# A change to a kernel

A Trainium2 kernel in raw Bass. Each change is traced through the code before it is run; then its result is given, and at the end why.

## The inputs

From the reference program:

~~~python
kernel_name = 'mk_prb_d1_jaxref_r8_7af6af'
~~~

The reference program's inputs, by name, type and shape:

~~~text
L0_attn_x: float32 [1, 2048, 256]
L0_attn_Wq: float32 [256, 256]
L0_attn_Wk: float32 [256, 64]
L0_attn_Wv: float32 [256, 64]
L0_attn_Wo: float32 [256, 256]
L0_attn_head_scales: float32 [8]
L0_ffn_W_syn: float32 [1024, 256]
L0_ffn_b_syn: float32 [1024]
L0_ffn_W_out: float32 [256, 1024]
L0_ffn_b_out: float32 [256]
L0_ffn_gamma: float32 [256]
L0_ffn_beta: float32 [256]
~~~

## The kernel

This version passes the check below. Parts that the changes do not touch are left out, as marked.

~~~python
from contextlib import ExitStack
import concourse.bass as bass
from concourse import mybir
F32 = mybir.dt.float32
F32R = mybir.dt.float32r
ALU = mybir.AluOpType
ACT = mybir.ActivationFunctionType
AX = mybir.AxisListType
P = 128
T, C = 2048, 256
H, G, D = 8, 2, 32
HG = H // G
HALF = D // 2
CHUNK = 512
NCH = T // CHUNK
NT = T // P
TPC = CHUNK // P
KC = C // P
N = 1024
NN = N // P
KTOP = max(1, int(N * (1.0 - 0.9)))
TOP_ROUNDS = (KTOP + 7) // 8
QKV = (H + 2 * G) * D
QK = (H + G) * D
STK = 3 * D
SROWS = STK + 2
GROWS = 5
ATT_SCALE = float(D) ** -0.5
LN_EPS = 1e-5
HI_ROW = 64
MASKED = -1e30
def build_plan():
    def side_units(item):
        k, a = item[0], item[1:]
        if k == "prep":
            return [(("xT",) + a, 150, 350, True), (("qkv",) + a, 1300, 2600, True),
                    (("qT", a[0], 0), 300, 600, True), (("qT", a[0], 1), 300, 600, False),
                    (("kT",) + a, 250, 600, False)]
        if k == "geo":
            return []
        if k == "max":
            t = a[0]
            return [(("S",) + a + (p,), 230, 130 + (CHUNK if p < t // TPC else (t % TPC + 1) * P), False)
                    for p in range(t // TPC + 1)]
        if k == "mrow":
            return [(("mT",) + a, 250, 1300, True)]
        if k == "quant":
            return [(("wsum",) + a, 100, 6000, True)] + [(("wT", a[0], i), 300, 600, True) for i in range(4)]
        if k == "ffn_up":
            return [(("xsT",) + a, 150, 800, True), (("z", a[0], 0), 1100, 600, True), (("z", a[0], 1), 1100, 28000, False)]
        if k == "ffn_down":
            return [(("hT", a[0], 0), 300, 1200, True), (("hT", a[0], 1), 300, 1200, False), (("fo",) + a, 1800, 1500, True)]
        if k == "oproj":
            return [(("o",) + a, 900, 400, False)]
        return []
    side = []
    for c in range(NCH):
        side += [("load", c)] if c == 0 else []
        side += [("prep", t) for t in range(TPC * c, TPC * c + TPC)]
        side += [("geo", c)]
        for t in range(TPC * c, TPC * c + TPC):
            side += [("max", t, h) for h in range(H)] + [("mx", t)]
        side += [("mrow", c), ("chunk_ready", c)]
    side += [("quant", 0), ("quant", 1)]
    for t in range(NT):
        side += [("ffn_up", t), ("ffn_down", t)]
    attention = []
    for c in range(NCH):
        for g in range(G):
            for kind in range(2):
                js = TPC * (c + 1)
                steps = []
                for j in range(js):
                    ncol = CHUNK - max(0, j - TPC * c) * P
                    pv = 470 * ncol // CHUNK * 2
                    s = 430 * ncol // CHUNK
                    steps.append(([("score", c, g, kind, j, 0), s], [("score", c, g, kind, j, 1), s],
                                  [("values", c, g, kind, j), pv], [("sums", c, g, kind, j), pv]))
                out = [steps[0][0], steps[0][1]]
                for j in range(js):
                    if j + 1 < js:
                        out += [steps[j + 1][0], steps[j][2], steps[j + 1][1], steps[j][3]]
                    else:
                        out += [steps[j][2], steps[j][3]]
                out += [[("epilogue", c, g, kind), 0]]
                attention += out
        attention += [[("attended", c), 0]]
    plan, units = [], {}
    pe, dve = 0.0, 0.0
    freed = [0.0, 0.0]
    ready = set()
    ai = 0
    si = 0
    pending = []
    late = []
    need = {0: 0, 1: 1, 2: 2, 3: 3}
    while ai < len(attention) or si < len(side) or pending or late:
        if not pending:
            if late and (late[0][0] <= pe or ai >= len(attention)):
                item = late.pop(0)[1]
                plan.append(item)
                pending = side_units(item)
            elif si < len(side):
                item = side[si]
                si += 1
                plan.append(item)
                if item[0] == "chunk_ready":
                    ready.add(item[1])
                pending = side_units(item)
                if not pending:
                    if item[0] == "geo":
                        dve += 7000
                    continue
        can_attend = ai < len(attention) and attention[ai][0][1] in ready
        if pending:
            name, pe_ns, dve_ns, after = pending[0]
            n = len(units)
            at = max(freed[n % 2], dve if after else 0.0)
            if at <= pe or not can_attend:
                units[name] = n
                plan.append(("unit",) + name)
                pe = max(pe, at) + pe_ns
                dve = max(dve, pe + 100) + dve_ns
                freed[n % 2] = dve
                pending.pop(0)
                continue
        if not can_attend:
            continue
        item, ns = attention[ai]
        ai += 1
        plan.append(item)
        pe += ns
        if item[0] == "epilogue":
            dve = max(dve, pe) + 1300
        if item[0] == "attended":
            late += [(pe + 12000, ("oproj", t)) for t in range(TPC * item[1], TPC * item[1] + TPC)]
    return plan, units
def attention_and_ternary_ffn(nc, x, Wq, Wk, Wv, Wo, head_scales, W_syn, b_syn, W_out, b_out, gamma, beta,
                              cos_table, sin_table, dirs_table, out):
    plan, unit = build_plan()
    order = {item: i for i, item in enumerate(plan)}
    ffn_last = {t: order[("unit", "fo", t)] > order[("unit", "o", t)] for t in range(NT)}
    score_index = {it: n for n, it in enumerate(i for i in plan if i[0] == "score")}
    pv_index = {it[1:]: n for n, it in enumerate(i for i in plan if i[0] == "sums")}
# ... lines 145 to 147 left out
    with ctx:
        def sb(name, shape, dt=F32):
            return ctx.enter_context(nc.sbuf_tensor(name, shape, dt))
        def pb(name, shape):
            return ctx.enter_context(nc.psum_tensor(name, shape, F32))
        def sem(name):
            return ctx.enter_context(nc.semaphore(name))
        res = sb("res", [P, NT, C])
        xn = sb("xn", [P, NT, C])
        w_qkv = sb("w_qkv", [P, KC, QKV])
        w_o = sb("w_o", [P, G, C])
        cos = sb("cos", [P, NT, D])
        sin = sb("sin", [P, NT, D])
        dirs = sb("dirs", [P, H, 3])
        all_scales = sb("all_scales", [P, H])
        scale_h = sb("scale_h", [P, G])
        q_nat = sb("q_nat", [P, H, STK], F32R)
        k_nat = sb("k_nat", [P, G, STK], F32R)
        geo_prod = sb("geo_prod", [P, 2, H, 3])
        geo_nat = sb("geo_nat", [P, 2, H])
        q_stack = sb("q_stack", [SROWS, 2, H, CHUNK], F32R)
        k_stack = sb("k_stack", [SROWS, G, T], F32R)
        q_geo = sb("q_geo", [P, 2, G, CHUNK], F32R)
        k_geo = sb("k_geo", [P, G, T], F32R)
        head_rows = sb("head_rows", [HI_ROW + 1, 2, CHUNK])
        geo_row = head_rows[0:H]
        b_up = head_rows[HI_ROW:HI_ROW + 1].rearrange("p a n -> p (a n)")
        geo_split = sb("geo_split", [32 + H, 2, CHUNK], F32R)
        geo_hi, geo_lo = geo_split[0:H], geo_split[32:32 + H]
        run_max = sb("run_max", [H, CHUNK])
        run_min = sb("run_min", [H, CHUNK])
# ... lines 179 to 184 left out
        ones = sb("ones", [P, P])
        probs = sb("probs", [P, 2, HG, CHUNK])
# ... lines 187 to 195 left out
        stats = sb("stats", [P, 6])
# ... lines 197 to 211 left out
        z, work = z_work[:, 0], z_work[:, 1]
        rot_a, rot_b = z[:, 0:QK], z[:, QK:2 * QK]
        qk = z[:, 2 * QK:3 * QK]
        xnT = work[:, 0:C].rearrange("p (k t) -> p k t", k=KC)
        w_raw = z_work[:].rearrange("p a n -> p (a n)")
        top8 = sb("top8", [P, TOP_ROUNDS, 8])
        h_split = sb("h_split", [P, 2, NN, P], F32R)
        h_hi, h_lo = h_split[:, 0], h_split[:, 1]
# ... lines 220 to 224 left out
        side = pb("side", [P, 2, CHUNK])
        scores = pb("scores", [P, 2, 2, CHUNK])
        acc = pb("acc", [P, 2, CHUNK])
        x_in = [sem(f"x_in{c}") for c in range(NCH)]
        w_in = sem("w_in")
# ... lines 230 to 234 left out
        side_full = sem("side_full")
        side_free = [sem("side_free0"), sem("side_free1")]
        var_ready = sem("var_ready")
# ... lines 238 to 245 left out
        score_full = sem("score_full")
        probs_ready = sem("probs_ready")
        probs_used = sem("probs_used")
        acc_full = sem("acc_full")
        raw_ready = sem("raw_ready")
        raw_free = sem("raw_free")
        mixed_ready = sem("mixed_ready")
        quant_ready = sem("quant_ready")
        hidden_ready = sem("hidden_ready")
        xb_ready = sem("xb_ready")
        y_ready = sem("y_ready")
        ffn_added = sem("ffn_added")
        stored = sem("stored")
        block = ctx.enter_context(nc.Block())
        def consumed(eng, n):
            eng.wait_ge(side_free[n % 2], n // 2 + 1)
        def bank(name):
            return side[:, unit[name] % 2]
        x_rows = x.rearrange("o (c i p) d -> c p (o i) d", p=P, i=TPC)
        out_rows = out.rearrange("o (t p) d -> t p (o d)", p=P)
        N_W_IN = 16 * 12
        N_CONSTS = 10
        @block.sync
        def _(sp):
            sp.dma_start(res[:, 0:TPC], x_rows[0]).then_inc(x_in[0], 16)
            for w, at in ((Wq, 0), (Wk, H * D), (Wv, QK)):
                sp.dma_start(w_qkv[:, :, at:at + w.shape[1]],
                             w.rearrange("(k p) n -> p k n", p=P)).then_inc(w_in, 16)
            sp.dma_start(cos[:], cos_table.rearrange("(t p) d -> p t d", p=P)).then_inc(w_in, 16)
            sp.dma_start(sin[:], sin_table.rearrange("(t p) d -> p t d", p=P)).then_inc(w_in, 16)
            sp.dma_start(dirs[:], dirs_table.rearrange("(o h) i -> o h i", o=1).broadcast_to([P, H, 3])).then_inc(w_in, 16)
            for c in range(1, NCH):
                sp.dma_start(res[:, TPC * c:TPC * c + TPC], x_rows[c]).then_inc(x_in[c], 16)
            sp.dma_start(w_o[:], Wo.rearrange("(g p) n -> p g n", p=P)).then_inc(w_in, 16)
            for t_, v_ in ((all_scales, head_scales), (b_down, b_out), (gam, gamma), (bet, beta)):
                sp.dma_start(t_[:], v_.rearrange("(o n) -> o n", o=1).broadcast_to([P, v_.shape[0]])).then_inc(w_in, 16)
            sp.dma_start(b_up, b_syn.rearrange("(o n) -> o n", o=1)).then_inc(w_in, 16)
            for item in plan:
                k = item[0]
                if k == "geo":
                    c = item[1]
                    b, cols = c % 2, slice(CHUNK * c, CHUNK * c + CHUNK)
                    sp.wait_ge(geo_ready, c + 1)
                    if c >= 2:
                        sp.wait_ge(acc_full, 2 * G * (c - 1))
                    for g in range(G):
                        hs_ = slice(HG * g, HG * g + HG)
                        for r, src in enumerate((geo_hi[hs_, 0], geo_lo[hs_, 0], geo_hi[hs_, 0])):
                            sp.dma_start(k_geo[r:r + 97:32, g, cols].bitcast(F32), src.bitcast(F32)).then_inc(geo_in[c], 16)
                        for r, src in enumerate((geo_hi[hs_, 1], geo_hi[hs_, 1], geo_lo[hs_, 1],
                                                 gm_hi[hs_], gm_lo[hs_])):
                            sp.dma_start(q_geo[r:r + 97:32, b, g, :].bitcast(F32), src.bitcast(F32)).then_inc(geo_in[c], 16)
                if k == "chunk_ready":
                    c = item[1]
                    consumed(sp, unit[("mT", c)])
                    for r, src in enumerate((m_hi, m_lo)):
                        for h in range(H):
                            sp.dma_start(q_stack[STK + r:STK + r + 1, c % 2, h, :].bitcast(F32),
                                         src[h:h + 1, :].bitcast(F32)).then_inc(m_in[c], 16)
                if item == ("quant", 0):
                    sp.wait_ge(nat_ready, NT)
                    sp.dma_start(w_raw.rearrange("p (a n) -> p a n", a=NN),
                                 W_syn.rearrange("(a p) n -> p a n", p=P)).then_inc(up_in, 16)
                if item == ("quant", 1):
                    sp.wait_ge(side_free[unit[("wT", 0, 3)] % 2], unit[("wT", 0, 3)] // 2 + 1)
                    sp.dma_start(w_raw.rearrange("p (a n) -> p a n", a=KC),
                                 W_out.rearrange("(a p) n -> p a n", p=P)).then_inc(down_in, 16)
                if k == "unit" and item[1] in ("o", "fo"):
                    t = item[2]
                    if ffn_last[t] == (item[1] == "fo"):
                        if ffn_last[t]:
                            sp.wait_ge(ffn_added, t + 1)
                        else:
                            consumed(sp, unit[("o", t)])
                        sp.dma_start(out_rows[t], res[:, t]).then_inc(stored, 16)
            sp.wait_ge(stored, 16 * NT)
        @block.gpsimd
        def _(pool):
            steps = [0]
            def link(ins):
                steps[0] += 1
                ins.then_inc(pool_step, 1)
                pool.wait_ge(pool_step, steps[0])
            consts = [0]
            def constant(ins):
                consts[0] += 1
                ins.then_inc(const_ready, 1)
                pool.wait_ge(const_ready, consts[0])
# ... lines 334 to 345 left out
            constant(nc.gpsimd.memset(b_up_r[:].bitcast(F32), 0.0))
            for item in plan:
                k = item[0]
                if k == "prep" and item[1] % TPC == 0:
                    pool.wait_ge(var_ready, item[1] // TPC + 1)
                    nc.gpsimd.tensor_tensor(rstd[:], mean_var[:, :, 1], minus_half[:], ALU.pow).then_inc(rstd_ready, 1)
                if k == "epilogue":
                    c, g, kind = item[1:]
                    n = epi_index[item[1:]]
                    pool.wait_ge(raw_ready, 2 * (n + 1))
                    if n == 0:
                        pool.wait_ge(w_in, N_W_IN)
# ... lines 358 to 366 left out
                    else:
# ... lines 368 to 370 left out
                        link(nc.gpsimd.tensor_tensor(mixed[:, g], o_raw[:], mixed[:, g], ALU.add))
                        pool.nop().then_inc(raw_free, 1)
                        pool.nop().then_inc(mixed_ready, 1)
                if k == "unit" and item[1] == "xsT":
                    t = item[2]
                    if t >= 1:
                        pool.wait_ge(y_ready, t)
                    nc.gpsimd.tensor_tensor(xb[:], xn[:, t], b_down[:], ALU.add).then_inc(xb_ready, 1)
                if k == "unit" and item[1] == "fo":
                    t = item[2]
# ... lines 381 to 385 left out
                    if ffn_last[t]:
                        consumed(pool, unit[("o", t)])
                    nc.gpsimd.tensor_tensor(res[:, t], res[:, t], y[:], ALU.add).then_inc(ffn_added, 1)
        @block.scalar
        def _(act):
            for item in plan:
                if item[0] != "score":
                    continue
                c, g, kind, j, pair = item[1:]
                n = score_index[item]
                off = max(0, j - TPC * c) * P
                slot = pv_index[(c, g, kind, j)]
                act.wait_ge(score_full, n + 1)
                if pair == 0 and slot >= 2:
                    act.wait_ge(probs_used, slot - 1)
                nc.scalar.activation(probs[:, slot % 2, 2 * pair:2 * pair + 2, off:], scores[:, n % 2, :, off:], ACT.Exp,
                                     scale=ATT_SCALE if kind == 0 else 1.0).then_inc(probs_ready, 1)
        @block.vector
        def _(dve):
            steps = [0]
            def mark(ins):
                steps[0] += 1
                ins.then_inc(dve_step, 1)
            def settle():
                dve.wait_ge(dve_step, steps[0])
            def link(ins):
                mark(ins)
                settle()
            def filled(name):
                dve.wait_ge(side_full, unit[name] + 1)
                return side[:, unit[name] % 2]
            def free(ins, name):
                ins.then_inc(side_free[unit[name] % 2], 1)
            def row_stats(c):
                dve.wait_ge(x_in[c], 16)
                for i in range(TPC):
                    link(nc.vector.bn_stats(stats[:], res[:, TPC * c + i]))
                    link(nc.vector.bn_aggr(mean_var[:, i, :], stats[:]))
                nc.vector.tensor_scalar(mean_var[:, :, 1], mean_var[:, :, 1], LN_EPS, None, ALU.add).then_inc(var_ready, 1)
                dve.wait_ge(rstd_ready, c + 1)
                for i in range(TPC):
                    nc.vector.tensor_scalar(xn[:, TPC * c + i], res[:, TPC * c + i], mean_var[:, i, 0:1],
                                            rstd[:, i:i + 1], ALU.subtract, ALU.mult).then_inc(xn_ready, 1)
# ... lines 429 to 435 left out
            settle()
            for item in plan:
                k, a = item[0], item[1:]
                if k == "prep" and a[0] % TPC == 0:
                    row_stats(a[0] // TPC)
                if k == "unit" and a[0] == "xT":
                    pt = filled(a)
                    free(nc.vector.tensor_copy(xnT, pt[:, 0:C].rearrange("p (k t) -> p k t", k=KC)), a)
                if k == "unit" and a[0] == "qkv":
# ... lines 445 to 464 left out
                    mark(nc.vector.tensor_copy(q_nat[:, :, D:2 * D], q))
                    mark(nc.vector.tensor_copy(k_nat[:, :, 0:D], kk))
                    mark(nc.vector.tensor_copy(k_nat[:, :, 2 * D:], kk))
                    mark(nc.vector.tensor_tensor(geo_prod[:, 1], q[:, :, 0:3], dirs[:], ALU.mult))
                    for g in range(G):
                        hs_ = slice(HG * g, HG * g + HG)
                        mark(nc.vector.tensor_tensor(geo_prod[:, 0, hs_], kk[:, g:g + 1, 0:3].broadcast_to([P, HG, 3]),
# ... lines 472 to 474 left out
                    mark(nc.vector.tensor_tensor(k_nat[:, :, D:2 * D], kk, k_nat[:, :, 0:D].bitcast(F32), ALU.subtract))
                    nc.vector.tensor_reduce(geo_nat[:], geo_prod[:], AX.X, ALU.add).then_inc(nat_ready, 1)
                    settle()
                    dve.wait_ge(nat_ready, t + 1)
                if k == "unit" and a[0] == "qT":
                    t, half = a[1:]
                    c, col = t // TPC, t % TPC * P
                    pt = filled(a)
                    if half == 0 and t % TPC == 0 and c >= 2:
                        dve.wait_ge(acc_full, 2 * G * (c - 1))
                    free(nc.vector.tensor_copy(q_stack[0:STK, c % 2, 4 * half:4 * half + 4, col:col + P],
                                               pt[0:STK].rearrange("p (h t) -> p h t", t=P)), a)
                if k == "unit" and a[0] == "kT":
                    t = a[1]
                    col = t % TPC * P
# ... lines 490 to 547 left out
                    if not ffn_last[t]:
                        dve.wait_ge(ffn_added, t + 1)
                    free(nc.vector.tensor_tensor(res[:, t], pt[:, 0:C], res[:, t], ALU.add), a)
                if k == "quant":
                    m = a[0]
                    dve.wait_ge(up_in if m == 0 else down_in, 16)
                    if m == 1:
                        consumed(dve, unit[("wT", 0, 3)])
# ... lines 556 to 584 left out
                    link(nc.vector.tensor_scalar(xs_hi[:], pt3, w_scale[:, 0:1], None, ALU.mult))
                    free(nc.vector.scalar_tensor_tensor(xs_lo[:], pt3, w_scale[:, 0:1], xs_hi[:].bitcast(F32), ALU.mult,
                                                        ALU.subtract), a)
                if k == "unit" and a[0] == "z":
                    t, half = a[1:]
                    pt = filled(a)
                    free(nc.vector.tensor_scalar(z[:, CHUNK * half:CHUNK * half + CHUNK], pt, 0.0, None, ALU.max), a)
                    if half == 1:
                        for b in range(2):
                            consumed(dve, unit[("z", t, b)])
                        cur = z
                        for r in range(TOP_ROUNDS):
                            link(nc.vector.max(top8[:, r], cur))
                            if r < TOP_ROUNDS - 1:
                                link(nc.vector.match_replace(work, top8[:, r], cur, -1.0))
                            cur = work
                        last = (KTOP - 1) % 8
                        nc.vector.scalar_tensor_tensor(work, z, top8[:, TOP_ROUNDS - 1, last:last + 1], z,
                                                       ALU.is_ge, ALU.mult).then_inc(hidden_ready, 1)
                        dve.wait_ge(hidden_ready, t + 1)
                if k == "unit" and a[0] == "hT":
                    t, half = a[1:]
                    pt = filled(a).rearrange("p (a t) -> p a t", t=P)
# ... lines 608 to 623 left out
        def _(pe):
            pe.wait_ge(const_ready, N_CONSTS)
            pe.wait_ge(masks_ready, 1)
            for item in plan:
                k, a = item[0], item[1:]
                if k == "unit":
# ... lines 630 to 673 left out
                    if a[0] == "wsum":
                        pe.wait_ge(quant_ready, a[1] + 1)
                        last = nc.tensor.matmul(pt[:, 0:1], ones[:], w_abs[:], start=True, stop=True)
                    if a[0] == "wT":
                        m, i = a[1:]
                        consumed(pe, unit[("wsum", m)])
                        for q in range(4):
# ... lines 681 to 758 left out
                        last = nc.tensor.matmul(acc[D * h:D * h + D, 0 if k == "values" else 1, off:], lhs,
                                                probs[:, slot % 2, h, off:], start=first, stop=end)
# ... lines 761 to 765 left out
_INS = ["L0_attn_x", "L0_attn_Wq", "L0_attn_Wk", "L0_attn_Wv", "L0_attn_Wo", "L0_attn_head_scales", "L0_ffn_W_syn",
        "L0_ffn_b_syn", "L0_ffn_W_out", "L0_ffn_b_out", "L0_ffn_gamma", "L0_ffn_beta"]
_OUTS = [((1, T, C), "float32")]
def shape_tables():
    import numpy as np
    inv = np.float32(1.0) / np.float32(10000.0) ** (np.arange(0, D, 2, dtype=np.float32) / np.float32(D))
    f = np.arange(T, dtype=np.float32)[:, None] * inv[None, :].astype(np.float32)
    cos, sin = np.cos(f).astype(np.float32), np.sin(f).astype(np.float32)
    signs = np.array([[sx, sy, sz] for sx in (1.0, -1.0) for sy in (1.0, -1.0) for sz in (1.0, -1.0)], dtype=np.float32)
    return {"cos_table": np.concatenate([cos, cos], axis=1), "sin_table": np.concatenate([-sin, sin], axis=1),
            "dirs_table": (signs / np.sqrt(3.0)).astype(np.float32)}
def kernel(**inputs):
    import numpy as _np
    import concourse.bacc as _bacc
    from concourse import mybir as _mybir
    from concourse.bass_utils import run_bass_kernel_spmd as _run
    nc = _bacc.Bacc("TRN2", target_bir_lowering=False, num_devices=1)
    arrays, args = {}, []
    for name, a in [(n, inputs[n]) for n in _INS] + list(shape_tables().items()):
        a = _np.ascontiguousarray(a)
        arrays[f"in_{name}_dram"] = a
        args.append(nc.dram_tensor(f"in_{name}_dram", a.shape, _mybir.dt.from_np(a.dtype), kind="ExternalInput").ap())
    for i, (shape, dtype) in enumerate(_OUTS):
        dt = _mybir.dt.from_np(_np.dtype(dtype))
        args.append(nc.dram_tensor(f"out_{i}_dram", shape, dt, kind="ExternalOutput").ap())
    attention_and_ternary_ffn(nc, *args)
    r = _run(nc, [arrays], core_ids=[0])
    return r.results[0]["out_0_dram"]
~~~

## The check

Each version is built for the chip and then run in the instruction-level simulator with its race detector on. The run must end, and the outputs must be finite and agree with the reference within bounds. A version can fail by a data race, a semaphore race, a deadlock, NaN or inf, wrong values, a read of memory that it has not written, or a refusal by the build. The simulator fills memory that was never written with NaN and refuses most reads of bytes that still belong to an earlier tile. The race detector takes semaphore waits and drains, with what follows from them, as order. Queue order serves between TensorE's matmuls and transposes, except in the row-tile case below; on another engine it does not order a compute instruction's write after an earlier compute instruction's read, whatever the distance. It also counts as data races, when nothing orders them, two engines on one PSUM bank and 32-partition quadrant, reads included; two matmuls from different row tiles of one tiling mode into one bank and quadrant; and two Pool instructions in which different Q7 cores both read or both write the same 16 partitions, the cores being counted from each operand's start partition. A wait on an engine's compute instruction covers its earlier compute instructions. Most reads of SBUF or PSUM bytes last written under another tensor's name are refused, padding included.

## Change 1, to the kernel above

~~~diff
--- before.py
+++ after.py
@@ -20,6 +20,10 @@
 NN = N // P
 KTOP = max(1, int(N * (1.0 - 0.9)))
 TOP_ROUNDS = (KTOP + 7) // 8
+RANKS = 16
+FIRST_GUESS = 3.31
+STEP_1, STEP_2 = 250, 400
+AIM = KTOP - RANKS / 2 - 0.5
 QKV = (H + 2 * G) * D
 QK = (H + G) * D
 STK = 3 * D
@@ -30,113 +34,138 @@
 HI_ROW = 64
 MASKED = -1e30
 def build_plan():
+    def op(cols):
+        return 110 + 1.04 * cols
     def side_units(item):
         k, a = item[0], item[1:]
-        if k == "prep":
-            return [(("xT",) + a, 150, 350, True), (("qkv",) + a, 1300, 2600, True),
-                    (("qT", a[0], 0), 300, 600, True), (("qT", a[0], 1), 300, 600, False),
-                    (("kT",) + a, 250, 600, False)]
-        if k == "geo":
-            return []
+        if k == "xT":
+            return [(("xT",) + a, 150, "dve", op(C), True)]
+        if k == "qkv":
+            return [(("qkv",) + a, 1300, "dve", 3700, True)]
+        if k == "stacks":
+            return [(("qT", a[0], 0), 250, "act", 650, True), (("qT", a[0], 1), 250, "act", 650, True),
+                    (("kT",) + a, 250, "dve", 2 * op(C), True)]
         if k == "max":
             t = a[0]
-            return [(("S",) + a + (p,), 230, 130 + (CHUNK if p < t // TPC else (t % TPC + 1) * P), False)
+            return [(("S",) + a + (p,), 230, "dve", 50 + op(CHUNK if p < t // TPC else (t % TPC + 1) * P), False)
                     for p in range(t // TPC + 1)]
         if k == "mrow":
-            return [(("mT",) + a, 250, 1300, True)]
+            return [(("mT",) + a, 250, "dve", 1300, True)]
         if k == "quant":
-            return [(("wsum",) + a, 100, 6000, True)] + [(("wT", a[0], i), 300, 600, True) for i in range(4)]
-        if k == "ffn_up":
-            return [(("xsT",) + a, 150, 800, True), (("z", a[0], 0), 1100, 600, True), (("z", a[0], 1), 1100, 28000, False)]
-        if k == "ffn_down":
-            return [(("hT", a[0], 0), 300, 1200, True), (("hT", a[0], 1), 300, 1200, False), (("fo",) + a, 1800, 1500, True)]
+            return ([(("wsum",) + a, 100, "dve", 4500, True)]
+                    + [(("wT", a[0], i), 250, "dve", op(CHUNK), True) for i in range(4)])
+        if k == "up_xs":
+            return [(("xsT",) + a, 150, "dve", 2 * op(C), False)]
+        if k == "up_z":
+            return [(("z", a[0], 0), 1100, "act", 700, True), (("z", a[0], 1), 1100, "act", 700, False)]
+        if k == "keep":
+            return [(("found",) + a, 60, "dve", 1600, False)]
+        if k == "down_h":
+            return [(("hT", a[0], 0), 250, "dve", 2 * op(CHUNK), True), (("hT", a[0], 1), 250, "dve", 2 * op(CHUNK), False)]
+        if k == "down_o":
+            return [(("fo",) + a, 1750, "dve", 1100, True)]
         if k == "oproj":
-            return [(("o",) + a, 900, 400, False)]
+            return [(("o",) + a, 900, "dve", op(C), False)]
         return []
+    alone = {"stats": 2500, "geo": 8500, "mx": 200, "weigh": 4600, "select": 7600}
+    def up(t):
+        return [("up_xs", t), ("up_z", t)]
     side = []
     for c in range(NCH):
-        side += [("load", c)] if c == 0 else []
-        side += [("prep", t) for t in range(TPC * c, TPC * c + TPC)]
+        tiles = list(range(TPC * c, TPC * c + TPC))
+        side += [("stats", c), ("xT", tiles[0]), ("qkv", tiles[0])]
+        for t in tiles:
+            side += [("xT", t + 1)] * (t + 1 in tiles) + [("stacks", t)] + [("qkv", t + 1)] * (t + 1 in tiles)
         side += [("geo", c)]
-        for t in range(TPC * c, TPC * c + TPC):
+        for t in tiles:
             side += [("max", t, h) for h in range(H)] + [("mx", t)]
         side += [("mrow", c), ("chunk_ready", c)]
-    side += [("quant", 0), ("quant", 1)]
-    for t in range(NT):
-        side += [("ffn_up", t), ("ffn_down", t)]
+    for m in range(2):
+        side += [("weigh", m), ("quant", m)]
+    side += up(0) + up(1)
+    for t in range(NT + 1):
+        side += [("select", t)] * (t < NT)
+        side += [("keep", t - 1)] * (t > 0) + [("up_xs", t + 2)] * (t + 2 < NT)
+        side += [("down_h", t - 1)] * (t > 0) + [("up_z", t + 2)] * (t + 2 < NT) + [("down_o", t - 1)] * (t > 0)
     attention = []
     for c in range(NCH):
         for g in range(G):
             for kind in range(2):
                 js = TPC * (c + 1)
-                steps = []
-                for j in range(js):
-                    ncol = CHUNK - max(0, j - TPC * c) * P
-                    pv = 470 * ncol // CHUNK * 2
-                    s = 430 * ncol // CHUNK
-                    steps.append(([("score", c, g, kind, j, 0), s], [("score", c, g, kind, j, 1), s],
-                                  [("values", c, g, kind, j), pv], [("sums", c, g, kind, j), pv]))
-                out = [steps[0][0], steps[0][1]]
+                attention += [("score", c, g, kind, 0, 0), ("score", c, g, kind, 0, 1)]
                 for j in range(js):
                     if j + 1 < js:
-                        out += [steps[j + 1][0], steps[j][2], steps[j + 1][1], steps[j][3]]
+                        attention += [("score", c, g, kind, j + 1, 0), ("values", c, g, kind, j),
+                                      ("score", c, g, kind, j + 1, 1), ("sums", c, g, kind, j)]
                     else:
-                        out += [steps[j][2], steps[j][3]]
-                out += [[("epilogue", c, g, kind), 0]]
-                attention += out
-        attention += [[("attended", c), 0]]
+                        attention += [("values", c, g, kind, j), ("sums", c, g, kind, j)]
+                attention += [("epilogue", c, g, kind)]
+        attention += [("attended", c)]
     plan, units = [], {}
-    pe, dve = 0.0, 0.0
+    now = {"pe": 0.0, "dve": 0.0, "act": 0.0}
     freed = [0.0, 0.0]
-    ready = set()
-    ai = 0
-    si = 0
-    pending = []
-    late = []
-    need = {0: 0, 1: 1, 2: 2, 3: 3}
+    exp_done, pair_of = [], {}
+    ready, attended = set(), set()
+    ai = si = 0
+    pending, late = [], []
     while ai < len(attention) or si < len(side) or pending or late:
-        if not pending:
-            if late and (late[0][0] <= pe or ai >= len(attention)):
+        blocked = si < len(side) and side[si][0] == "stats" and side[si][1] >= 2 and side[si][1] - 2 not in attended
+        if not pending and not blocked and ((late and late[0][0] <= now["pe"]) or si < len(side) or (late and ai >= len(attention))):
+            if late and (late[0][0] <= now["pe"] or si >= len(side)):
                 item = late.pop(0)[1]
-                plan.append(item)
-                pending = side_units(item)
-            elif si < len(side):
+            else:
                 item = side[si]
                 si += 1
-                plan.append(item)
-                if item[0] == "chunk_ready":
-                    ready.add(item[1])
-                pending = side_units(item)
-                if not pending:
-                    if item[0] == "geo":
-                        dve += 7000
-                    continue
-        can_attend = ai < len(attention) and attention[ai][0][1] in ready
+            plan.append(item)
+            if item[0] == "chunk_ready":
+                ready.add(item[1])
+            if item[0] in alone:
+                now["dve"] += alone[item[0]]
+            pending = side_units(item)
+            if not pending:
+                continue
+        can_attend = ai < len(attention) and attention[ai][1] in ready
         if pending:
-            name, pe_ns, dve_ns, after = pending[0]
+            name, pe_ns, reader, ns, after = pending[0]
             n = len(units)
-            at = max(freed[n % 2], dve if after else 0.0)
-            if at <= pe or not can_attend:
+            at = max(freed[n % 2], now["dve"] if after else 0.0)
+            if at <= now["pe"] or not can_attend:
                 units[name] = n
                 plan.append(("unit",) + name)
-                pe = max(pe, at) + pe_ns
-                dve = max(dve, pe + 100) + dve_ns
-                freed[n % 2] = dve
+                now["pe"] = max(now["pe"], at) + pe_ns
+                now[reader] = max(now[reader], now["pe"] + 100) + ns
+                if name[0] == "z" and name[2] == 1:
+                    now["act"] += 3500
+                freed[n % 2] = now[reader]
                 pending.pop(0)
                 continue
         if not can_attend:
             continue
-        item, ns = attention[ai]
+        item = attention[ai]
         ai += 1
         plan.append(item)
-        pe += ns
+        if item[0] in ("score", "values", "sums"):
+            c, j = item[1], item[4]
+            share = 1 - max(0, j - TPC * c) / TPC
+        if item[0] == "score":
+            if len(exp_done) >= 2:
+                now["pe"] = max(now["pe"], exp_done[-2])
+            now["pe"] += 430 * share + (60 if share < 1 else 0)
+            now["act"] = max(now["act"], now["pe"] + 100) + 190 + 853 * share
+            exp_done.append(now["act"])
+            pair_of[item] = now["act"]
+        if item[0] == "values":
+            now["pe"] = max(now["pe"], pair_of[("score",) + item[1:] + (1,)] + 50)
+        if item[0] in ("values", "sums"):
+            now["pe"] += 940 * share
         if item[0] == "epilogue":
-            dve = max(dve, pe) + 1300
+            now["dve"] = max(now["dve"], now["pe"]) + 4000
         if item[0] == "attended":
-            late += [(pe + 12000, ("oproj", t)) for t in range(TPC * item[1], TPC * item[1] + TPC)]
+            attended.add(item[1])
+            late += [(now["pe"] + 12000, ("oproj", t)) for t in range(TPC * item[1], TPC * item[1] + TPC)]
     return plan, units
 def attention_and_ternary_ffn(nc, x, Wq, Wk, Wv, Wo, head_scales, W_syn, b_syn, W_out, b_out, gamma, beta,
-                              cos_table, sin_table, dirs_table, out):
+                              cos_table, sin_table, small_table, out):
     plan, unit = build_plan()
     order = {item: i for i, item in enumerate(plan)}
     ffn_last = {t: order[("unit", "fo", t)] > order[("unit", "o", t)] for t in range(NT)}
@@ -156,9 +185,11 @@
         xn = sb("xn", [P, NT, C])
         w_qkv = sb("w_qkv", [P, KC, QKV])
         w_o = sb("w_o", [P, G, C])
-        cos = sb("cos", [P, NT, D])
-        sin = sb("sin", [P, NT, D])
-        dirs = sb("dirs", [P, H, 3])
+        tables = sb("tables", [P, 2, NT, D])
+        cos, sin = tables[:, 0], tables[:, 1]
+        small = sb("small", [P, H * 3 + RANKS])
+        dirs = small[:, 0:H * 3].rearrange("p (h i) -> p h i", i=3)
+        ranks = small[:, H * 3:]
         all_scales = sb("all_scales", [P, H])
         scale_h = sb("scale_h", [P, G])
         q_nat = sb("q_nat", [P, H, STK], F32R)
@@ -169,10 +200,10 @@
         k_stack = sb("k_stack", [SROWS, G, T], F32R)
         q_geo = sb("q_geo", [P, 2, G, CHUNK], F32R)
         k_geo = sb("k_geo", [P, G, T], F32R)
-        head_rows = sb("head_rows", [HI_ROW + 1, 2, CHUNK])
+        head_rows = sb("head_rows", [P, 2, CHUNK])
         geo_row = head_rows[0:H]
         b_up = head_rows[HI_ROW:HI_ROW + 1].rearrange("p a n -> p (a n)")
-        geo_split = sb("geo_split", [32 + H, 2, CHUNK], F32R)
+        geo_split = sb("geo_split", [P, 2, CHUNK], F32R)
         geo_hi, geo_lo = geo_split[0:H], geo_split[32:32 + H]
         run_max = sb("run_max", [H, CHUNK])
         run_min = sb("run_min", [H, CHUNK])
@@ -213,6 +244,16 @@
         rot_a, rot_b = z[:, 0:QK], z[:, QK:2 * QK]
         qk = z[:, 2 * QK:3 * QK]
         xnT = work[:, 0:C].rearrange("p (k t) -> p k t", k=KC)
+        z_buf = [z, tables[:].rearrange("p a t d -> p (a t d)"), head_rows[:].rearrange("p a n -> p (a n)")]
+        junk = geo_split[:, 0].bitcast(mybir.dt.bfloat16)
+        z_sum = sb("z_sum", [P, 2])
+        guess = sb("guess", [P, 3, 8])
+        found = sb("found", [P, 3, 1])
+        thresh = sb("thresh", [P, 3, 1])
+        search = sb("search", [P, 4])
+        top16 = sb("top16", [P, RANKS])
+        onehot = sb("onehot", [P, RANKS])
+        n_found = sb("n_found", [1, 1], mybir.dt.int32)
         w_raw = z_work[:].rearrange("p a n -> p (a n)")
         top8 = sb("top8", [P, TOP_ROUNDS, 8])
         h_split = sb("h_split", [P, 2, NN, P], F32R)
@@ -251,6 +292,10 @@
         raw_free = sem("raw_free")
         mixed_ready = sem("mixed_ready")
         quant_ready = sem("quant_ready")
+        search_ready = sem("search_ready")
+        act_step = sem("act_step")
+        fallback_step = sem("fallback_step")
+        found_ready = sem("found_ready")
         hidden_ready = sem("hidden_ready")
         xb_ready = sem("xb_ready")
         y_ready = sem("y_ready")
@@ -271,9 +316,9 @@
             for w, at in ((Wq, 0), (Wk, H * D), (Wv, QK)):
                 sp.dma_start(w_qkv[:, :, at:at + w.shape[1]],
                              w.rearrange("(k p) n -> p k n", p=P)).then_inc(w_in, 16)
-            sp.dma_start(cos[:], cos_table.rearrange("(t p) d -> p t d", p=P)).then_inc(w_in, 16)
-            sp.dma_start(sin[:], sin_table.rearrange("(t p) d -> p t d", p=P)).then_inc(w_in, 16)
-            sp.dma_start(dirs[:], dirs_table.rearrange("(o h) i -> o h i", o=1).broadcast_to([P, H, 3])).then_inc(w_in, 16)
+            sp.dma_start(cos, cos_table.rearrange("(t p) d -> p t d", p=P)).then_inc(w_in, 16)
+            sp.dma_start(sin, sin_table.rearrange("(t p) d -> p t d", p=P)).then_inc(w_in, 16)
+            sp.dma_start(small[:], small_table.broadcast_to([P, H * 3 + RANKS])).then_inc(w_in, 16)
             for c in range(1, NCH):
                 sp.dma_start(res[:, TPC * c:TPC * c + TPC], x_rows[c]).then_inc(x_in[c], 16)
             sp.dma_start(w_o[:], Wo.rearrange("(g p) n -> p g n", p=P)).then_inc(w_in, 16)
@@ -302,11 +347,11 @@
                         for h in range(H):
                             sp.dma_start(q_stack[STK + r:STK + r + 1, c % 2, h, :].bitcast(F32),
                                          src[h:h + 1, :].bitcast(F32)).then_inc(m_in[c], 16)
-                if item == ("quant", 0):
+                if item == ("weigh", 0):
                     sp.wait_ge(nat_ready, NT)
                     sp.dma_start(w_raw.rearrange("p (a n) -> p a n", a=NN),
                                  W_syn.rearrange("(a p) n -> p a n", p=P)).then_inc(up_in, 16)
-                if item == ("quant", 1):
+                if item == ("weigh", 1):
                     sp.wait_ge(side_free[unit[("wT", 0, 3)] % 2], unit[("wT", 0, 3)] // 2 + 1)
                     sp.dma_start(w_raw.rearrange("p (a n) -> p a n", a=KC),
                                  W_out.rearrange("(a p) n -> p a n", p=P)).then_inc(down_in, 16)
@@ -346,8 +391,8 @@
             constant(nc.gpsimd.memset(b_up_r[:].bitcast(F32), 0.0))
             for item in plan:
                 k = item[0]
-                if k == "prep" and item[1] % TPC == 0:
-                    pool.wait_ge(var_ready, item[1] // TPC + 1)
+                if k == "stats":
+                    pool.wait_ge(var_ready, item[1] + 1)
                     nc.gpsimd.tensor_tensor(rstd[:], mean_var[:, :, 1], minus_half[:], ALU.pow).then_inc(rstd_ready, 1)
                 if k == "epilogue":
                     c, g, kind = item[1:]
@@ -371,8 +416,8 @@
                         link(nc.gpsimd.tensor_tensor(mixed[:, g], o_raw[:], mixed[:, g], ALU.add))
                         pool.nop().then_inc(raw_free, 1)
                         pool.nop().then_inc(mixed_ready, 1)
-                if k == "unit" and item[1] == "xsT":
-                    t = item[2]
+                if k == "down_h":
+                    t = item[1]
                     if t >= 1:
                         pool.wait_ge(y_ready, t)
                     nc.gpsimd.tensor_tensor(xb[:], xn[:, t], b_down[:], ALU.add).then_inc(xb_ready, 1)
@@ -388,18 +433,57 @@
                     nc.gpsimd.tensor_tensor(res[:, t], res[:, t], y[:], ALU.add).then_inc(ffn_added, 1)
         @block.scalar
         def _(act):
+            steps = [0]
+            def link(ins):
+                steps[0] += 1
+                ins.then_inc(act_step, 1)
+                act.wait_ge(act_step, steps[0])
             for item in plan:
-                if item[0] != "score":
-                    continue
-                c, g, kind, j, pair = item[1:]
-                n = score_index[item]
-                off = max(0, j - TPC * c) * P
-                slot = pv_index[(c, g, kind, j)]
-                act.wait_ge(score_full, n + 1)
-                if pair == 0 and slot >= 2:
-                    act.wait_ge(probs_used, slot - 1)
-                nc.scalar.activation(probs[:, slot % 2, 2 * pair:2 * pair + 2, off:], scores[:, n % 2, :, off:], ACT.Exp,
-                                     scale=ATT_SCALE if kind == 0 else 1.0).then_inc(probs_ready, 1)
+                k, a = item[0], item[1:]
+                if k == "score":
+                    c, g, kind, j, pair = a
+                    n = score_index[item]
+                    off = max(0, j - TPC * c) * P
+                    slot = pv_index[(c, g, kind, j)]
+                    act.wait_ge(score_full, n + 1)
+                    if pair == 0 and slot >= 2:
+                        act.wait_ge(probs_used, slot - 1)
+                    nc.scalar.activation(probs[:, slot % 2, 2 * pair:2 * pair + 2, off:], scores[:, n % 2, :, off:], ACT.Exp,
+                                         scale=ATT_SCALE if kind == 0 else 1.0).then_inc(probs_ready, 1)
+                if k == "unit" and a[0] == "qT":
+                    t, half = a[1:]
+                    c, col = t // TPC, t % TPC * P
+                    act.wait_ge(side_full, unit[a] + 1)
+                    if half == 0 and t % TPC == 0 and c >= 2:
+                        act.wait_ge(acc_full, 2 * G * (c - 1))
+                    nc.scalar.copy(q_stack[0:STK, c % 2, 4 * half:4 * half + 4, col:col + P],
+                                   side[0:STK, unit[a] % 2].rearrange("p (h t) -> p h t", t=P)
+                                   ).then_inc(side_free[unit[a] % 2], 1)
+                if k == "unit" and a[0] == "z":
+                    t, half = a[1:]
+                    zt = z_buf[t % 3]
+                    act.wait_ge(side_full, unit[a] + 1)
+                    if half == 0:
+                        if t >= 3:
+                            act.wait_ge(hidden_ready, t - 2)
+                        if t == 0:
+                            consumed(act, unit[("wT", 1, 3)])
+                    nc.scalar.activation(zt[:, CHUNK * half:CHUNK * half + CHUNK], side[:, unit[a] % 2], ACT.Relu,
+                                         accum_out=z_sum[:, half:half + 1]).then_inc(side_free[unit[a] % 2], 1)
+                    if half == 1:
+                        for b in range(2):
+                            consumed(act, unit[("z", t, b)])
+                        q = guess[:, t % 3]
+                        link(nc.scalar.mul(q[:, 0:1], z_sum[:, 0:1], -FIRST_GUESS / N))
+                        link(nc.scalar.activation(q[:, 1:2], z_sum[:, 1:2], ACT.Identity, bias=q[:, 0:1],
+                                                  scale=-FIRST_GUESS / N))
+                        link(nc.scalar.activation(junk, zt, ACT.Sign, bias=q[:, 1:2], accum_out=q[:, 2:3]))
+                        link(nc.scalar.activation(q[:, 3:4], q[:, 2:3], ACT.Copy, scale=0.5 / STEP_1,
+                                                  bias=1 + (N / 2 - AIM) / STEP_1))
+                        link(nc.scalar.activation(q[:, 4:5], q[:, 1:2], ACT.Copy, scale=q[:, 3:4]))
+                        nc.scalar.activation(junk, zt, ACT.Sign, bias=q[:, 4:5],
+                                             accum_out=q[:, 5:6]).then_inc(search_ready, 1)
+                        act.wait_ge(search_ready, t + 1)
         @block.vector
         def _(dve):
             steps = [0]
@@ -436,8 +520,8 @@
             settle()
             for item in plan:
                 k, a = item[0], item[1:]
-                if k == "prep" and a[0] % TPC == 0:
-                    row_stats(a[0] // TPC)
+                if k == "stats":
+                    row_stats(a[0])
                 if k == "unit" and a[0] == "xT":
                     pt = filled(a)
                     free(nc.vector.tensor_copy(xnT, pt[:, 0:C].rearrange("p (k t) -> p k t", k=KC)), a)
@@ -465,7 +549,7 @@
                     mark(nc.vector.tensor_copy(q_nat[:, :, D:2 * D], q))
                     mark(nc.vector.tensor_copy(k_nat[:, :, 0:D], kk))
                     mark(nc.vector.tensor_copy(k_nat[:, :, 2 * D:], kk))
-                    mark(nc.vector.tensor_tensor(geo_prod[:, 1], q[:, :, 0:3], dirs[:], ALU.mult))
+                    mark(nc.vector.tensor_tensor(geo_prod[:, 1], q[:, :, 0:3], dirs, ALU.mult))
                     for g in range(G):
                         hs_ = slice(HG * g, HG * g + HG)
                         mark(nc.vector.tensor_tensor(geo_prod[:, 0, hs_], kk[:, g:g + 1, 0:3].broadcast_to([P, HG, 3]),
@@ -476,14 +560,6 @@
                     nc.vector.tensor_reduce(geo_nat[:], geo_prod[:], AX.X, ALU.add).then_inc(nat_ready, 1)
                     settle()
                     dve.wait_ge(nat_ready, t + 1)
-                if k == "unit" and a[0] == "qT":
-                    t, half = a[1:]
-                    c, col = t // TPC, t % TPC * P
-                    pt = filled(a)
-                    if half == 0 and t % TPC == 0 and c >= 2:
-                        dve.wait_ge(acc_full, 2 * G * (c - 1))
-                    free(nc.vector.tensor_copy(q_stack[0:STK, c % 2, 4 * half:4 * half + 4, col:col + P],
-                                               pt[0:STK].rearrange("p (h t) -> p h t", t=P)), a)
                 if k == "unit" and a[0] == "kT":
                     t = a[1]
                     col = t % TPC * P
@@ -548,7 +624,7 @@
                     if not ffn_last[t]:
                         dve.wait_ge(ffn_added, t + 1)
                     free(nc.vector.tensor_tensor(res[:, t], pt[:, 0:C], res[:, t], ALU.add), a)
-                if k == "quant":
+                if k == "weigh":
                     m = a[0]
                     dve.wait_ge(up_in if m == 0 else down_in, 16)
                     if m == 1:
@@ -585,23 +661,50 @@
                     link(nc.vector.tensor_scalar(xs_hi[:], pt3, w_scale[:, 0:1], None, ALU.mult))
                     free(nc.vector.scalar_tensor_tensor(xs_lo[:], pt3, w_scale[:, 0:1], xs_hi[:].bitcast(F32), ALU.mult,
                                                         ALU.subtract), a)
-                if k == "unit" and a[0] == "z":
-                    t, half = a[1:]
-                    pt = filled(a)
-                    free(nc.vector.tensor_scalar(z[:, CHUNK * half:CHUNK * half + CHUNK], pt, 0.0, None, ALU.max), a)
-                    if half == 1:
-                        for b in range(2):
-                            consumed(dve, unit[("z", t, b)])
-                        cur = z
+                if k == "select":
+                    t = a[0]
+                    zt, q = z_buf[t % 3], guess[:, t % 3]
+                    dve.wait_ge(search_ready, t + 1)
+                    link(nc.vector.tensor_scalar(search[:, 0:1], q[:, 5:6], 0.5 / STEP_2,
+                                                 1 + (N / 2 - AIM) / STEP_2, ALU.mult, ALU.add))
+                    link(nc.vector.tensor_scalar(search[:, 1:2], search[:, 0:1], q[:, 4:5], -1.0, ALU.mult, ALU.mult))
+                    link(nc.vector.tensor_scalar(work, zt, search[:, 1:2], None, ALU.is_ge, ALU.add,
+                                                 accum_out=search[:, 2:3]))
+                    mark(nc.vector.tensor_scalar(search[:, 3:4], search[:, 2:3], -1.0, float(KTOP), ALU.mult, ALU.add))
+                    link(nc.vector.scalar_tensor_tensor(work, zt, search[:, 1:2], zt, ALU.is_lt, ALU.mult))
+                    link(nc.vector.max(top16[:, 0:8], work))
+                    link(nc.vector.match_replace(work, top16[:, 0:8], work, -1.0))
+                    mark(nc.vector.max(top16[:, 8:16], work))
+                    nc.vector.tensor_scalar(onehot[:], ranks, search[:, 3:4], None, ALU.is_equal, ALU.add,
+                                            accum_out=found[:, t % 3]).then_inc(found_ready, 1)
+                    dve.wait_ge(found_ready, t + 1)
+                    link(nc.vector.scalar_tensor_tensor(onehot[:], ranks, search[:, 3:4], top16[:], ALU.is_equal, ALU.mult,
+                                                        accum_out=thresh[:, t % 3]))
+                if k == "unit" and a[0] == "found":
+                    t = a[1]
+                    zt = z_buf[t % 3]
+                    free(nc.vector.tensor_copy(n_found[:], filled(a)[0:1, 0:1]), a)
+                    consumed(dve, unit[a])
+                    rows_found = dve.value_load(n_found[0:1, 0:1], min_val=0, max_val=P)
+                    before = (2 * TOP_ROUNDS) * t
+                    with dve.If(rows_found < P):
+                        cur = zt
                         for r in range(TOP_ROUNDS):
-                            link(nc.vector.max(top8[:, r], cur))
+                            nc.vector.max(top8[:, r], cur).then_inc(fallback_step, 1)
+                            dve.wait_ge(fallback_step, before + 2 * r + 1)
                             if r < TOP_ROUNDS - 1:
-                                link(nc.vector.match_replace(work, top8[:, r], cur, -1.0))
+                                nc.vector.match_replace(work, top8[:, r], cur, -1.0).then_inc(fallback_step, 1)
+                                dve.wait_ge(fallback_step, before + 2 * r + 2)
                             cur = work
                         last = (KTOP - 1) % 8
-                        nc.vector.scalar_tensor_tensor(work, z, top8[:, TOP_ROUNDS - 1, last:last + 1], z,
-                                                       ALU.is_ge, ALU.mult).then_inc(hidden_ready, 1)
-                        dve.wait_ge(hidden_ready, t + 1)
+                        nc.vector.tensor_copy(thresh[:, t % 3], top8[:, TOP_ROUNDS - 1, last:last + 1]
+                                              ).then_inc(fallback_step, 1)
+                    with dve.Else():
+                        dve.sem_inc(fallback_step, 2 * TOP_ROUNDS)
+                    dve.wait_ge(fallback_step, before + 2 * TOP_ROUNDS)
+                    nc.vector.scalar_tensor_tensor(work, zt, thresh[:, t % 3], zt, ALU.is_ge,
+                                                   ALU.mult).then_inc(hidden_ready, 1)
+                    dve.wait_ge(hidden_ready, t + 1)
                 if k == "unit" and a[0] == "hT":
                     t, half = a[1:]
                     pt = filled(a).rearrange("p (a t) -> p a t", t=P)
@@ -674,6 +777,9 @@
                     if a[0] == "wsum":
                         pe.wait_ge(quant_ready, a[1] + 1)
                         last = nc.tensor.matmul(pt[:, 0:1], ones[:], w_abs[:], start=True, stop=True)
+                    if a[0] == "found":
+                        pe.wait_ge(found_ready, a[1] + 1)
+                        last = nc.tensor.matmul(pt[0:1, 0:1], found[:, a[1] % 3], ones[:, 0:1], start=True, stop=True)
                     if a[0] == "wT":
                         m, i = a[1:]
                         consumed(pe, unit[("wsum", m)])
@@ -772,8 +878,9 @@
     f = np.arange(T, dtype=np.float32)[:, None] * inv[None, :].astype(np.float32)
     cos, sin = np.cos(f).astype(np.float32), np.sin(f).astype(np.float32)
     signs = np.array([[sx, sy, sz] for sx in (1.0, -1.0) for sy in (1.0, -1.0) for sz in (1.0, -1.0)], dtype=np.float32)
+    ranks = np.arange(1, RANKS + 1, dtype=np.float32)
     return {"cos_table": np.concatenate([cos, cos], axis=1), "sin_table": np.concatenate([-sin, sin], axis=1),
-            "dirs_table": (signs / np.sqrt(3.0)).astype(np.float32)}
+            "small_table": np.concatenate([(signs / np.sqrt(3.0)).astype(np.float32).ravel(), ranks])[None, :]}
 def kernel(**inputs):
     import numpy as _np
     import concourse.bacc as _bacc
~~~

### Trace

1. The diff in order.
- Constants: `RANKS`, `FIRST_GUESS`, `STEP_1`, `STEP_2`, `AIM`.
- `build_plan`: `prep` splits into `stats`, `xT`, `qkv`, `stacks`; `quant` into `weigh` and `quant`; the FFN into `up_xs`, `up_z`, `select`, `keep`, `down_h`, `down_o`. There is a new unit `found`.
- Buffers: `tables` joins `cos` and `sin`; `small` holds `dirs` and `ranks`; `head_rows` and `geo_split` gain partitions; new `z_buf`, `junk`, `z_sum`, `guess`, `found`, `thresh`, `search`, `top16`, `onehot`, `n_found`.
- Semaphores: `search_ready`, `act_step`, `fallback_step`, `found_ready`.
- SP: the table DMAs and the `weigh` keys. Pool: the `stats` key, and `xb` moved to `down_h`.
- ScalarE takes the `qT` and `z` units. VectorE loses both and gains `select` and `found`. TensorE gains the `found` matmul.
- `shape_tables` now emits `small_table`.

2. Load count. The `w_in` DMAs are three weights, `cos`, `sin`, `small`, `w_o`, four broadcast vectors and `b_up`: 12 in all. `N_W_IN = 16 * 12` still holds. `small` is 24 + 16 = 40 columns, and `small_table` is [1, 40].

3. Does the planner stall? `blocked` holds `stats` for c >= 2 until `attended` c-2. Those attention items belong to a ready chunk, so they are appended and the block lifts. After the side list ends, `late` items pop once attention is done. All engines walk this one plan, so a wait on an earlier item cannot form a cycle.

4. Two engines now increment `side_free`. Can unit n+2's increment pass for unit n's? TensorE refills a bank only after the earlier unit there is freed, so increments of one parity come in unit order even when ScalarE frees one and VectorE the next. Bank exclusivity follows from the same wait. The refill wait itself is in left-out lines; the printed `consumed` arithmetic agrees with it.

5. The removed VectorE `qT` block held `filled(a)` and the `acc_full` wait. ScalarE now has both: `act.wait_ge(side_full, unit[a] + 1)` and `act.wait_ge(acc_full, 2 * G * (c - 1))`. VectorE rewrites `q_nat` at `qkv(t+1)`. Is the transpose read still covered? `kT(t)` follows both `qT` units on TensorE, and VectorE's wait on `side_full` for `kT(t)` covers them. A later `S` or score reading `q_stack` comes after refills of both banks, which needed ScalarE's frees. SP keeps its own `acc_full` wait at `geo`.

6. `xs_hi` and `xs_lo`: VectorE no longer waits on `z`. Writing for tile t+2 follows the wait on unit `xsT(t+2)`, which TensorE issues after `z(t+1)`. The Trainium skill states that matmuls complete in program order, so the older reads are finished.

7. ScalarE, tile 0. `consumed(act, unit[("wT", 1, 3)])` orders `z` after VectorE's last reads of `w_raw`, and after all VectorE uses of `cos`, `sin` and `geo_row`. Tile 3 reuses `z_buf[0]`: `hidden_ready >= 1` means tile 0's final `scalar_tensor_tensor` ended. Tile 15 waits for 13, so tile 12 is done. `z(t+2)` sits after `keep(t-1)` in the plan, so the producer precedes it. `guess` has the same three-slot guard. `z_sum` is read only after `consumed(act, unit[("z", t, b)])` for both halves, and each search step is linked.

8. `junk` is 512 four-byte words seen as 1024 bf16, matching `zt`. It overlays `geo_hi[:, 0]` and `geo_lo[:, 0]`, which SP's DMAs read for chunk 3. Does a wait on `geo_in[3]` precede the first Sign? The printed ScalarE code has none. SP issue order does not prove DMA completion. TensorE must wait on `geo_in[3]` before it uses `q_geo`, and `z(0)` reaches ScalarE through TensorE, so that wait would give the order if the plan puts it ahead of `z(0)`.

9. Plan estimate: chunk 2 attention costs about 10.5 × 2740 × 4 = 115 us of TensorE time plus about 45 us of side work. Chunk 3's side list costs about 115 us of VectorE time, and two `weigh`/`quant` passes about 24 us. `z(0)` therefore lands close to the first chunk 3 score, probably before kind 1 starts some 40 us later. A wait at the chunk's first score would give the order by this path; one at kind 1 would not by itself. The wait is in left-out lines, so this path stays open.

10. `select(t)`. `search[:, 1:2]` is the positive threshold: q[4] is negative and is multiplied by -1. The rank is 102 - count. `top16` holds the 16 largest values below the threshold, `onehot` picks the rank, and `found` is 1 only for ranks 1 to 16. The unlinked marks for `search[:, 3:4]` and for `top16[:, 8:16]` are covered by the next `link` and by the `found_ready` wait.

11. `work` is written by `select(t)`, then by `keep(t-1)`, then read by `hT(t-1)`. `select(t+1)` comes after VectorE's waits on both `hT` units, so nothing is lost.

12. Fallback count: `KTOP` = 102, `TOP_ROUNDS` = 13. Taken: 13 max + 12 replace + 1 copy = 26; not taken: `sem_inc` of 26. `before` = 26t, and the last max waits for before + 25. Tile 15 ends at 416. Both arms agree, and a failed search on any row gives the exact old threshold.

13. `n_found` is written from the PSUM bank and loaded after `consumed(dve, unit[a])`. The `found` matmul reads `found[:, t % 3]` after `found_ready`. Its [1,1] PSUM output and int32 SBUF copy are legal shapes and memories. `tensor_scalar` and ScalarE accumulators go to SBUF.

14. Pool: `xb(t)` at `down_h(t)` waits `y_ready >= t`, which `fo(t-1)` earlier in the plan supplies. It still precedes `fo(t)`.

15. Weighing: the arithmetic, counters and buffer rotations close. The riskiest access is the Sign write to `junk` over `geo_split`; no printed wait on `geo_in[3]` stands before it, though the TensorE path can order it. A pass is the likelier forecast, with a data race there as the main alternative.

Verdict before the run: it passes the check (chance of passing: 60 in 100).

### Result

The version passed the check.

## Why change 1 passed

A near version deadlocked:

~~~text
DeadlockException: Deadlock detected!
simulate(): machine quiescent with 46 timeline(s) still parked — deadlock:
  core 0 I-1373: parked on SemWait { wait: SyncWait { sync_type: semaphore, id: 128, ant_name: Some("score_full"), wait_mode: sem_ge_imm, wait_value: Some(241), wait_reg: None }, receive_overhead_ns: 4 }
  core 0 I-211: parked on SemWait { wait: SyncWait { sync_type: semaphore, id: 143, ant_name: Some("ffn_added"), wait_mode: sem_ge_imm, wait_value: Some(1), wait_reg: None }, receive_overhead_ns: 0 }
[cut]
~~~

From that version to this one:

~~~diff
--- before.py
+++ after.py
@@ -417,6 +417,6 @@
                         pool.nop().then_inc(raw_free, 1)
                         pool.nop().then_inc(mixed_ready, 1)
-                if k == "unit" and item[1] == "xsT":
-                    t = item[2]
+                if k == "down_h":
+                    t = item[1]
                     if t >= 1:
                         pool.wait_ge(y_ready, t)
~~~

The weakest place was Pool's single `xb` buffer. The new plan puts `up(0) + up(1)` before any `select`, and `up_xs` for t+2 ahead of `down_o` for t-1. So the units run xsT(0), xsT(1), xsT(2), xsT(3), and only then fo(0).

In the near version Pool handled `xb` at `xsT` and ran `pool.wait_ge(y_ready, t)` there. At xsT(1) it needs `y_ready` 1, at xsT(2) it needs 2, at xsT(3) it needs 3. Pool's own fo(0) add, which gives `ffn_added` 1, and any intervening `epilogue` steps stand behind those waits.

The message agrees. I-211 waits for `ffn_added` 1. I-1373 waits for `score_full` 241, the 49th score of chunk 3 (32 + 64 + 96 = 192 precede it), so attention stopped too. Which of these waits held Pool is not shown; the likely path to attention is through VectorE, which waits for `ffn_added` 1 at fo(1) and so frees no more side banks for TensorE.

Keyed on `if k == "down_h":`, xb(t) follows fo(t-1), since `down_o` for t-1 ends the planner's trip before the one holding `down_h` for t. The rule, from the code: an in-order queue must not wait for something that needs its own later instructions.

On a chip. No chip run of this version is shown, and a pass in the simulator leaves that open.

The trace in hindsight. The forecast was right. Step 14 decided it: `down_h(t)` waits for what `fo(t-1)` "earlier in the plan supplies". It did not say what the old key would have done.

Step 3 is inexact: "late items pop once attention is done". The code also pops them while attention runs, once `late[0][0] <= now["pe"]`.

Step 7 lists `cos`, `sin` and `geo_row` but omits `b_up`, row 64 of `head_rows`, which tile 2 overwrites; its reader is in left-out lines. Steps 8 and 9 left the `junk` overlay open on left-out lines and an estimated plan. The pass settles both accesses for the simulator only, without showing the wait. Step 4 also leaned on an unseen refill wait.

To carry over. When a plan is reordered to run stages ahead, list each engine's queue in the new order and check that every wait's producer needs nothing placed later on that same queue, above all where a single buffer's reuse wait is tied to the moved stage.
